# A change to a kernel

A Trainium2 kernel in raw Bass. Each change is traced through the code before it is run; then its result is given, and at the end why.

## The inputs

The reference program's inputs, by name, type and shape:

~~~text
L0_attn_x: float32 [8, 512, 128]
L0_attn_w_qkv: float32 [384, 128]
L0_attn_w_proj: float32 [128, 128]
L0_attn_b_proj: float32 [128]
L0_ffn_gamma: float32 [128]
L0_ffn_beta: float32 [128]
L0_ffn_Wg: float32 [8, 128]
L0_ffn_W1: float32 [8, 128, 512]
L0_ffn_b1: float32 [8, 512]
L0_ffn_W2: float32 [8, 512, 128]
L0_ffn_b2: float32 [8, 128]
L0_c: float32 [8, 128]
L0_wmod: float32 [128, 768]
L1_attn_Wq: float32 [128, 128]
L1_attn_bq: float32 [128]
L1_attn_Wk: float32 [128, 128]
L1_attn_bk: float32 [128]
L1_attn_Wv: float32 [128, 1024]
L1_attn_bv: float32 [1024]
L1_attn_gamma: float32 [128]
L1_attn_beta: float32 [128]
L1_ffn_gate_w: float32 [8, 128]
L1_ffn_expert_w: float32 [8, 128, 128]
L1_c: float32 [8, 128]
L1_wmod: float32 [128, 768]
~~~

## The kernel

This version passes the check below. Parts that the changes do not touch are left out, as marked.

~~~python
import concourse.bass as bass
from concourse import mybir
from contextlib import ExitStack
f32 = mybir.dt.float32
bf16 = mybir.dt.bfloat16
i32 = mybir.dt.int32
ALU = mybir.AluOpType
ACT = mybir.ActivationFunctionType
AX = mybir.AxisListType
P = 128
B, S, D = 8, 512, 128
PAIRS = B // 2
NT = 2 * S // P
QL = S // NT
NC = S // P
EPS = 1e-5
E = 8
F = 512
FC = F // P
H0, DH0 = 16, 8
H1, DH1 = 8, 16
# ... lines 22 to 24 left out
HEADS, GROUPS = B * H1, 2 * B
TILES = 2 * NT + E - 1
# ... lines 27 to 33 stand in the diff
    return range(4 * g, min(4 * g + 4, TILES))
def plan():
    ops, last = {}, {}
    def op(eng, kind, i, j, length, *after, take=None, give=None):
        key = eng, kind, i, j
        deps = [a if len(a) == 2 else (a, 0.0) for a in after if a]
        if (eng, kind) in last:
            deps.append((last[eng, kind], 0.0))
        last[eng, kind] = key
        ops[key] = (length, deps, take, give)
        return key
    def of(eng, kind, i=0, j=0, lag=0.0):
        return ((eng, kind, i, j), lag)
    def ring(ok, eng, kind, i=0, j=0, lag=0.0):
        return of(eng, kind, i, j, lag) if ok else None
    PE, ACT, DVE, POOL, SP = "PE", "ACT", "DVE", "POOL", "SP"
    START = {PE: 7.0, ACT: 7.0, DVE: 9.0, POOL: 9.0, SP: 20.0}
# ... lines 51 to 58 stand in the diff
            op(ACT, "pm", l, k, 1.1, of(PE, "pm", l, k), give=("pm", l, k))
    op(DVE, "ps", 0, 0, 2.7, of(ACT, "pm", 0, 1))
    op(DVE, "ps", 1, 0, 2.0, of(ACT, "pm", 0, 1), ring(True, DVE, "apr"))
# ... lines 62 to 70 stand in the diff
    def own_norm(kind, i, *after):
        op(DVE, kind, i, 0, 2.6, *after)
        op(POOL, kind, i, 0, 1.8, of(DVE, kind, i, lag=.1))
    for i in range(PAIRS):
        own_norm("an1", i, ring(i, DVE, "an2", i - 1))
        op(DVE, "an2", i, 0, 2.2, of(POOL, "an1", i, lag=.1), ring(i, PE, "aot", i - 1), ring(i, DVE, "apr", i - 1))
# ... lines 77 to 83 stand in the diff
            op(PE, "akv", i, j, 1.0, of(ACT, "atr", i), take="pair")
            op(ACT, "akv", i, j, 1.8, of(PE, "akv", i, j), of(DVE, "aph", i), ring(i, PE, "akx", i - 1), give=("akv", i, j))
# ... lines 86 to 115 left out
        for T in range(TILES):
# ... lines 117 to 122 left out
                   ring(q > 1, PE, "bh", (q - 2) // TG, tiles_of((q - 2) % TG)[-1]), take="one")
                op(ACT, "bxt", i, g, .8, of(PE, "bxt", i, g),
                   ring(q > 1, PE, "bh", (q - 2) // TG, tiles_of((q - 2) % TG)[-1]), give=("bxt", i, g))
# ... lines 126 to 140 left out
    for p in range(PAIRS):
# ... lines 142 to 146 left out
        op(PE, "ctr", p, 0, 1.1, of(DVE, "cn4", p), take="pair")
        op(ACT, "ctr", p, 0, 1.5, of(PE, "ctr", p), ring(p, PE, "cpv", 2 * p - 1), ring(p, PE, "cpq", 2 * p - 1), ring(not p, PE, "apr", PAIRS - 1),
# ... lines 149 to 155 stand in the diff
            op(PE, "cpv", b, 0, 1.0, of(ACT, "ctr", p), take="pair")
# ... lines 157 to 163 stand in the diff
            for h in range(H1):
                n, gr = H1 * b + h, 2 * b + h // 4
# ... lines 166 to 182 left out
        for k in range(2):
            op(PE, "fin", p, k, 1.1, of(ACT, "pvo", 4 * p + 3), take="pair")
            op(DVE, "fin", p, k, 1.35, of(PE, "fin", p, k), ring(p, POOL, "fin", p - 1), of(DVE, "bcb", PAIRS - 1),
               give=("fin", p, k))
# ... lines 187 to 194 stand in the diff
        op(PE, "dtr", i, 0, 1.1, of(DVE, "dn2", i), take="pair")
        op(ACT, "dtr", i, 0, 2.0, of(PE, "dtr", i), ring(i > 1, PE, "dx", i - 2, NT - 1), ring(i > 1, PE, "dlg", i - 2), give=("dtr", i, 0))
# ... lines 197 to 206 left out
def arrange(ops, start):
# ... lines 208 to 210 left out
        for d, lag in deps:
# ... lines 212 to 226 left out
    vacant, count, use = {"pair": [0.0] * 2, "one": [0.0] * 3}, {"pair": [0] * 2, "one": [0] * 3}, {}
# ... lines 228 to 230 left out
    for _ in ops:
# ... lines 232 to 240 left out
        length, _, take, give = ops[k]
# ... lines 242 to 251 left out
        for u, lag in users[k]:
# ... lines 253 to 258 left out
        self.eng, self.sem, self.n = eng, sem, 0
    def count(self, ins):
        ins.then_inc(self.sem, 1)
        self.n += 1
# ... lines 263 to 267 left out
def build(nc, io, out):
    ctx = ExitStack()
    with ctx:
        ctx.enter_context(nc.allow_non_contiguous_dma(reason="small weights, laid out by columns once"))
        def sb(name, shape, dt=f32):
            return ctx.enter_context(nc.sbuf_tensor(name, shape, dt))
        def sem(name):
            return ctx.enter_context(nc.semaphore(name))
# ... lines 276 to 278 left out
        X = sb("X", [P, PAIRS * NT, D])
        modb = sb("modb", [P, 2, PAIRS, 4, D])
        identf = sb("identf", [P, P])
        identb = sb("identb", [P, P], bf16)
        mhalf = sb("mhalf", [P, NT])
        scales = sb("scales", [P, NT, 2])
# ... lines 285 to 299 stand in the diff
        dm2 = sb("dm2", [P, 1])
# ... lines 301 to 304 left out
        wa = sb("wa", [P, NT, D])
        xTa = sb("xTa", [P, NT * P])
        bufa = sb("bufa", [P, 6144])
        hb2 = sb("hb2", [P, 2, NT, D])
# ... lines 309 to 323 left out
        class Area:
            def __init__(self, base, size):
                self.base, self.size, self.o = base, size, 0
            def take(self, *shape):
                n = 1
                for k in shape:
                    n *= k
                x = self.base[:, self.o:self.o + n]
                self.o += n
                assert self.o <= self.size, (self.o, self.size)
                if len(shape) == 1:
# ... lines 335 to 341 stand in the diff
        hr = aa.take(2, NC, D)
# ... lines 343 to 354 left out
        ab = Area(bufb[:, :], BUFB)
        hs = ab.take(HR, FC, P)
        xq = ab.take(2, 4 * P)
        ys = ab.take(2, 4, D)
        xg = ab.take(3, 4, D)
# ... lines 360 to 367 stand in the diff
            gw[k] = ab.take(NT, E)
# ... lines 369 to 372 left out
        sq, pm = ab.take(E, E), ab.take(NT, E)
# ... lines 374 to 380 left out
        before, thr = ab.take(E, E), ab.take(24)
        b2_blocks, gates, gatesT = ab.take(NT, D), ab.take(NT, E), ab.take(P)
        ad = Area(bufb[:, :], BUFB)
        exp_raw = ad.take(E, D)
        expT = ad.take(E, D)
        zd = ad.take(NT, D)
        xTd = [ad.take(NT * P) for _ in range(2)]
# ... lines 388 to 394 left out
        stf = stk[:, :, :, :].rearrange("p k h n -> p (k h n)").bitcast(f32)
        cwide = stf[:, 0:1024].rearrange("p (l b q) -> p l b q", l=2, b=B)
# ... lines 397 to 425 stand in the diff
            sem("b_" + n) for n in ("z", "tr", "logits", "exp", "mask", "ranks",
                                    "tile_experts", "slots", "slots_turned", "hidden", "y", "combined", "gates", "gates_turned",
                                    "second_bias", "scattered"))
# ... lines 429 to 444 stand in the diff
            return modb[:, blk, pair, at, :].unsqueeze(1).broadcast_to([P, NT, D])
        def tiles(buf, pair):
            return buf[:, pair * NT:pair * NT + NT, :]
# ... lines 448 to 450 left out
        def psum(kind, i=0, j=0):
            cls, n, _ = USE[kind, i, j]
            return bank(2 * n, 2) if cls == "pair" else bank(4 + n)
        def freed(kind, i=0, j=0):
            cls, n, _ = USE[kind, i, j]
            return free[cls][n]
        def granted(pe, kind, i=0, j=0):
# ... lines 458 to 460 left out
        def emptied(eng, kind, i=0, j=0):
            cls, n, k = USE[kind, i, j]
            eng.wait_ge(free[cls][n], k + 1)
        def tokens4(ps, j):
# ... lines 465 to 502 stand in the diff
                    eng.wait_ge(b_et, i + 1)
# ... lines 504 to 511 stand in the diff
                    if j == 0:
# ... lines 513 to 528 left out
                        .then_inc(ys_out[q % 2], 16)
# ... lines 530 to 539 stand in the diff
                if kind == "cto":
# ... lines 541 to 545 left out
                if kind == "cst":
# ... lines 547 to 551 left out
                    for lo, js in ((0, 3), (3, 2), (5, 1)):
                        eng.dma_start(qst[i % 2][DH1 * lo:DH1 * (lo + js), :, :], rows(0, 0, js)).then_inc(s_in[i % 2], 16)
                    for at, k in enumerate((0, 0, 0, 1, 1, 2)):
                        eng.dma_start(kst[i % 2][DH1 * at:DH1 * at + DH1, :, :], rows(1, k, k + 1))\
# ... lines 556 to 562 stand in the diff
                        eng.dma_start(out[2 * i + bb].rearrange("(h q) d -> q h d", q=QL),
                                      X[QL * bb:QL * (bb + 1), NT * i:NT * (i + 1), :]).then_inc(d_out, 16)
            eng.wait_ge(d_out, 16 * B)
        @block.gpsimd
        def _(p):
# ... lines 568 to 607 left out
            for kind, i, j in ORDER["POOL"]:
# ... lines 609 to 623 left out
                if kind == "pk":
                    own.link(nc.gpsimd.memset(kpat, 0.0))
                    for k in range(2):
                        own.link(nc.gpsimd.affine_select(out=kpat, in_=kpat, compare_op=ALU.not_equal, fill=-1.0, base=-4 * k,
# ... lines 628 to 640 stand in the diff
                    p.wait_ge(a_z, i + 1)
# ... lines 642 to 644 left out
                if kind == "bsc":
                    if j == 0:
                        p.wait_ge(b_pos, i + 1)
                        p.wait_ge(b_z, i + 1)
                        if i == 0:
                            p.wait_ge(zx, 32)
# ... lines 651 to 679 left out
                if kind == "fin":
# ... lines 681 to 683 left out
                    tt(tiles(X, i), tiles(X, i), Fb[:, :, :], ALU.add).then_inc(c_x, 1)
                if kind == "dx":
                    n = NT * i + j
                    emptied(p, "dx", i, j)
                    if i:
                        p.wait_ge(d_x, i)
                    y = prod[:, n % 3]
                    own.link(tt(y[:, 0:4], y[:, 0:4], y[:, 4:8], ALU.add))
                    own.link(tt(y[:, 0:2], y[:, 0:2], y[:, 2:4], ALU.add))
# ... lines 693 to 717 stand in the diff
                    a.wait_ge(a_tr, i + 1)
                    if i:
                        a.wait_ge(a_pr, i)
                    for t in range(2):
                        for bb in range(2):
                            last = nc.scalar.activation(x4a[:, bb, 4 * t:4 * t + 4, :], tokens4(ps, t)[:, bb], ACT.Identity,
                                                        bias=colm[:, 0, 0, 2 * i + bb:2 * i + bb + 1],
                                                        scale=colm[:, 0, 1, 2 * i + bb:2 * i + bb + 1])
                    last.then_inc(freed(*it), 1)
                if kind == "aq":
# ... lines 728 to 730 left out
                    for bb in range(2):
                        a.wait_ge(a_q, 2 * i + bb + 1)
                        nc.scalar.activation(hq_e[:, bb, :], ps[:, S * bb:S * bb + S], ACT.Exp)
                        last = nc.scalar.activation(hr[:, bb].rearrange("p c d -> p (c d)"), ps[:, S * bb:S * bb + S], ACT.Relu)
                    last.then_inc(freed(*it), 1)
                if kind == "akv":
# ... lines 737 to 743 left out
                    nc.scalar.activation(hr[:, j], kv[:, :, 0:D], ACT.Relu).then_inc(freed(*it), 1)
                if kind == "aot":
                    a.wait_ge(a_oT, i + 1)
                    for bb in range(2):
                        last = nc.scalar.copy(oaT.rearrange("p (t b q) -> p b t q", b=2, t=NT)[:, bb],
                                              ps[:, 512 * bb:512 * bb + 512].rearrange("p (t q) -> p t q", t=NT))
# ... lines 750 to 762 stand in the diff
                    nc.scalar.activation(gw["p"], gw["l"], ACT.Exp).then_inc(b_ex, 1)
                if kind == "bgt":
# ... lines 765 to 767 left out
                    nc.scalar.copy(gatesT[0:NT * E, :], ps[0:NT * E, 0:P]).then_inc(freed(*it), 1)
                if kind == "bxt":
                    q, n = TG * i + j, P * len(tiles_of(j))
# ... lines 771 to 778 stand in the diff
                    if n >= HR:
# ... lines 780 to 786 stand in the diff
                    a.wait_ge(b_y, TILES * i + tiles_of(j)[-1] + 1)
                    if q >= 2:
                        a.wait_ge(ys_out[q % 2], 16 * (q // 2))
                    nc.scalar.copy(ys[:, q % 2, 0:m, :], psum("by", i, 4 * j)[:, 0:m * D].rearrange("p (t d) -> p t d", d=D))\
                        .then_inc(freed("by", i, 4 * j), 1)
                if kind == "ctr":
                    a.wait_ge(c_tr, i + 1)
                    if i == 0:
                        a.wait_ge(a_pr, PAIRS)
                    if i:
                        a.wait_ge(c_v, 2 * i)
                        a.wait_ge(c_qk, 4 * i)
# ... lines 799 to 809 stand in the diff
                        a.wait_ge(c_qk, 2 * i + t + 1)
                        nc.scalar.activation(terms[:, t, 0, :], ps[:, 512 * t:512 * t + 512], ACT.Identity,
                                             bias=bqk[:, t:t + 1]).then_inc(c_t1, 1)
                if kind == "mt":
# ... lines 814 to 817 left out
                    nc.scalar.copy(mT[:, i % 2, :], ps.bitcast(bf16)[0:12, 0:S]).then_inc(freed(*it), 1)
# ... lines 819 to 823 left out
                    a.dma_start(qst[b % 2][KS:KM, 4 * h:4 * h + 4, :],
                                mT[:, i % 2, :].unsqueeze(1).broadcast_to([12, 4, S])).then_inc(m_in[i % 2], 16)
                if kind == "ex":
                    if i == 0 and j == 0:
                        a.wait_ge(a_x, PAIRS)
# ... lines 829 to 838 left out
                if kind == "dtr":
# ... lines 840 to 844 left out
                    for t in range(2):
                        for bb in range(2):
                            last = nc.scalar.activation(x4[:, bb, 4 * t:4 * t + 4, :], tokens4(ps, t)[:, bb], ACT.Identity,
                                                        bias=colm[:, 1, 0, 2 * i + bb:2 * i + bb + 1],
                                                        scale=colm[:, 1, 1, 2 * i + bb:2 * i + bb + 1])
                    last.then_inc(freed(*it), 1)
        @block.vector
        def _(v):
# ... lines 853 to 919 left out
            for kind, i, j in ORDER["DVE"]:
                it = kind, i, j
                if it in USE and kind != "bgt":
                    ps = psum(*it)
                if kind == "pc":
                    v.wait_ge(s_mod_c, 1)
                    c4 = ps[:, 0:4 * B].rearrange("p (l j b) -> p l j b", l=2, j=2)
                    own.count(nc.vector.tensor_copy(colm[:, :, 0, :], c4[:, :, 0, :]))
                    nc.vector.tensor_scalar(colm[:, :, 1, :], c4[:, :, 1, :], 1.0, None, ALU.add).then_inc(freed(*it), 1)
                    emptied(v, "pc")
                    nc.vector.tensor_copy(dm2[:, :], half[:, 0:1]).then_inc(s_col, 1)
                if kind == "ps":
# ... lines 932 to 936 left out
                    nc.vector.tensor_copy(dm2[:, :], half[:, 0:1]).then_inc(s_pt, 1)
                if kind == "pvw":
                    v.wait_ge(ld["v"], 32)
# ... lines 940 to 946 stand in the diff
                        v.wait_ge(a_oT, i)
                    normalise("an1", i, tiles(X, i), za, a_z)
# ... lines 949 to 970 left out
                if kind == "anm":
# ... lines 972 to 980 left out
                    last.then_inc(freed(*it), 1)
                if kind == "apr":
                    xt = tiles(X, i)
                    v.wait_ge(s_pt, 1)
                    v.wait_ge(a_pr, i + 1)
                    tt(za, ps.rearrange("p (t d) -> p t d", t=NT), modrow(0, i, 2), ALU.mult).then_inc(freed(*it), 1)
# ... lines 987 to 989 left out
                if kind == "bn1":
                    v.wait_ge(a_x, i + 1)
                    own_stats(kind, i, tiles(X, i))
# ... lines 993 to 998 stand in the diff
                    own.link(tt(h, h, modrow(0, i, 4), ALU.mult))
# ... lines 1000 to 1006 left out
                if kind == "blm":
# ... lines 1008 to 1014 left out
                    tt(g["l"], lg, over_experts(g["m"]), ALU.subtract).then_inc(freed("blg", i), 1)
# ... lines 1016 to 1126 left out
                if kind == "fin":
                    if i:
                        v.wait_ge(c_x, i)
                    if i == 0:
                        v.wait_ge(b_cb, PAIRS)
# ... lines 1132 to 1134 left out
                    for hh in range(4):
                        last = tt(Fb[:, 4 * j + hh, :].rearrange("p (r k) -> p r k", r=8), t[:, :, hh, 0:DH1],
# ... lines 1137 to 1145 stand in the diff
                if kind == "dn2":
                    if i:
                        v.wait_ge(d_tr, i)
                    normalise("dn1", i, tiles(X, i), zd, d_z)
                if kind == "dlg":
                    v.wait_ge(d_lg, i + 1)
                    lg = ps[:, 0:NT * E].rearrange("p (t e) -> p t e", t=NT)
                    own.link(nc.vector.tensor_reduce(md, lg, axis=AX.X, op=ALU.max))
                    tt(wd_, lg, over_experts(md), ALU.is_ge).then_inc(freed(*it), 1)
# ... lines 1155 to 1158 left out
                if kind == "dx":
                    n = NT * i + j
                    v.wait_ge(d_mm, n + 1)
                    if n >= 3:
                        v.wait_ge(d_sum, n - 2)
                    tt(prod[:, n % 3], ps.rearrange("p (e d) -> p e d", e=E),
                       ohd[i % 2][:, j, :].unsqueeze(2).broadcast_to([P, E, D]), ALU.mult).then_inc(freed(*it), 1)
                if kind == "ds":
                    xt = tiles(X, i)
                    v.wait_ge(d_sum, NT * (i + 1))
                    own.link(tt(accd, accd, modrow(1, i, 5), ALU.mult))
                    tt(xt, xt, accd, ALU.add).then_inc(d_x, 1)
        @block.tensor
        def _(pe):
            pe.wait_ge(consts, 1)
            for kind, i, j in ORDER["PE"]:
                it = kind, i, j
# ... lines 1176 to 1178 left out
                if kind == "pc":
                    pe.wait_ge(ld["mod"], 32)
                    pe.wait_ge(s_wx, 1)
                    for l, js in enumerate(((0, 1), (3, 4))):
                        for k, m in enumerate(js):
# ... lines 1184 to 1194 stand in the diff
                        o = ps[:, 512 * (r % 2):512 * (r % 2) + 512]
                        if i == 0:
                            last = nc.tensor.matmul(o, lhs, wmod[:, 0, 2 * D:6 * D], start=True, stop=True)
                        else:
# ... lines 1199 to 1207 stand in the diff
                        last = nc.tensor.transpose(ps[:, P * t:P * t + P], za[:, t, :], identf[:, :])
# ... lines 1209 to 1215 stand in the diff
                            .then_inc(a_q, 1)
                if kind == "akv":
# ... lines 1218 to 1222 left out
                if kind == "akx":
                    for bb in range(2):
                        pe.wait_ge(a_pk, 2 * i + bb + 1)
# ... lines 1226 to 1249 left out
                if kind == "btr":
                    pe.wait_ge(b_z, i + 1)
                    for t in range(NT):
# ... lines 1253 to 1262 stand in the diff
                    if i == 0:
# ... lines 1264 to 1272 left out
                if kind == "bgt":
                    pe.wait_ge(b_gt, i + 1)
                    nc.tensor.transpose(ps[0:NT * E, 0:P], gates.rearrange("p t e -> p (t e)"), identf[:, :]).then_inc(b_gT, 1)
                if kind == "bgb":
                    if i == 0:
                        pe.wait_ge(ld["b2"], 16 * NT)
# ... lines 1279 to 1284 left out
                if kind == "bxt":
                    q = TG * i + j
                    pe.wait_ge(x_in[q % 3], 16 * (q // 3 + 1))
                    for t in range(len(tiles_of(j))):
                        last = nc.tensor.transpose(ps[:, P * t:P * t + P], xg[:, q % 3, t, :], identf[:, :])
                    last.then_inc(b_xt, 1)
# ... lines 1291 to 1308 stand in the diff
                    pe.wait_ge(c_z, i + 1)
                    for t in range(NT):
                        last = nc.tensor.transpose(ps[:, P * t:P * t + P], Hb[:, t, :], identf[:, :])
                    last.then_inc(c_tr, 1)
# ... lines 1313 to 1318 stand in the diff
                        nc.tensor.matmul(ps[:, S * t:S * t + S], wqkv1[:, t, :], xTcb, start=True, stop=True).then_inc(c_qk, 1)
# ... lines 1320 to 1357 left out
                if kind == "fin":
                    pe.wait_ge(c_ot, 4 * (i + 1))
                    for r in range(8):
# ... lines 1361 to 1371 stand in the diff
                        last = nc.tensor.transpose(ps[:, P * t:P * t + P], zd[:, t, :], identf[:, :])
                    last.then_inc(d_tr, 1)
# ... lines 1374 to 1395 stand in the diff
    from concourse import mybir as _mybir
# ... lines 1397 to 1404 stand in the diff
    build(nc, io, out)
    r = _run(nc, [arrays], core_ids=[0])
    return r.results[0]["out_0_dram"]
~~~

## The check

Each version is built for the chip and then run in the instruction-level simulator with its race detector on. The run must end, and the outputs must be finite and agree with the reference within bounds. A version can fail by a data race, a semaphore race, a deadlock, NaN or inf, wrong values, a read of memory that it has not written, or a refusal by the build. The simulator fills memory that was never written with NaN and refuses most reads of bytes that still belong to an earlier tile.

## Change 1, to the kernel above

~~~diff
--- before.py
+++ after.py
@@ -27,7 +27,8 @@
 TG = (TILES + 3) // 4
 HR = 6
 WR = 5
-W1ROW, W2ROW = F + FC, FC * D
+W2AT = F + FC
+ROW = W2AT + FC * D
 PR = 2
 BUFB = 17920
 def tiles_of(g):
@@ -51,8 +52,6 @@
     op(SP, "ldv", 0, 0, 15.0)
     op(PE, "pc", 0, 0, 1.9, take="pair")
     op(DVE, "pc", 0, 0, .5, of(PE, "pc"), give=("pc", 0, 0))
-    op(PE, "pw", 0, 0, 1.1, take="pair")
-    op(ACT, "pw", 0, 0, .6, of(PE, "pw"), give=("pw", 0, 0))
     for l in range(2):
         for k in range(2):
             op(PE, "pm", l, k, 3.4, of(DVE, "pc"), ring(l, DVE, "apr"), take="pair")
@@ -62,9 +61,6 @@
     op(DVE, "ps", 2, 0, 4.3, of(ACT, "pm", 1, 1), ring(True, DVE, "apr", 1))
     op(DVE, "pvw", 0, 0, 2.4, of(SP, "ldv", lag=10.0), ring(True, DVE, "apr", 1))
     op(POOL, "pk", 0, 0, 8.0, ring(True, POOL, "anx"))
-    op(POOL, "pb", 0, 0, 2.0, ring(True, POOL, "anx"))
-    op(PE, "pb", 0, 0, .6, of(POOL, "pb"), take="pair")
-    op(ACT, "pb", 0, 0, .3, of(PE, "pb"), give=("pb", 0, 0))
     def norm(kind, i, *after):
         op(DVE, kind, i, 0, 1.7, *after)
         op(POOL, kind, i, 0, 3.5, of(DVE, kind, i))
@@ -77,7 +73,7 @@
         op(POOL, "anx", i, 0, 3.0, of(DVE, "an2", i), of(DVE, "ps", 0), ring(i, POOL, "anx", i - 1))
         op(PE, "atr", i, 0, 1.1, of(DVE, "an2", i), take="pair")
         op(ACT, "atr", i, 0, 2.0, of(PE, "atr", i), of(DVE, "pc"), ring(i, PE, "apr", i - 1), give=("atr", i, 0))
-        op(PE, "aq", i, 0, 1.8, of(ACT, "atr", i), of(ACT, "pw"), take="pair")
+        op(PE, "aq", i, 0, 1.8, of(ACT, "atr", i), take="pair")
         op(ACT, "aq", i, 0, 2.4, of(PE, "aq", i), ring(i, PE, "anm", i - 1, 1), ring(i, DVE, "apk", i - 1, 1), give=("aq", i, 0))
         op(DVE, "aph", i, 0, 1.35, of(ACT, "aq", i))
         for j in range(2):
@@ -149,7 +145,7 @@
            give=("ctr", p, 0))
         for b in (2 * p, 2 * p + 1):
             op(PE, "cpq", b, 0, 1.8, of(ACT, "ctr", p), ring(not b, DVE, "pvw"), take="pair")
-            op(ACT, "cpq", b, 0, 1.4, of(PE, "cpq", b), of(ACT, "pb"), ring(b, SP, "cto", b - 1, lag=4.5))
+            op(ACT, "cpq", b, 0, 1.4, of(PE, "cpq", b), ring(b, SP, "cto", b - 1, lag=4.5))
             op(DVE, "cpq", b, 0, 1.5, of(ACT, "cpq", b), ring(b, POOL, "cpt", b - 1), ring(not b, SP, "ckp", lag=4.0),
                give=("cpq", b, 0))
             op(POOL, "cpt", b, 0, 3.3, of(DVE, "cpq", b), ring(b, SP, "cto", b - 1, lag=4.5))
@@ -157,7 +153,7 @@
             op(DVE, "cpv", b, 0, .8, of(PE, "cpv", b), ring(b > 2, PE, "pv", 2 * b - 5, NC - 1), ring(b == 2, DVE, "blm", PAIRS - 1),
                give=("cpv", b, 0))
             if not b:
-                op(SP, "ckp", 0, 0, 1.0, of(DVE, "bcb", 0), of(DVE, "pvw"), of(ACT, "pb"), of(DVE, "ps", 2), of(POOL, "pk"))
+                op(SP, "ckp", 0, 0, 1.0, of(DVE, "bcb", 0), of(DVE, "pvw"), of(DVE, "ps", 2), of(POOL, "pk"))
             op(SP, "cto", b, 0, .6, of(POOL, "cpt", b), ring(b, SP, "cst", b - 1, lag=8.0))
             op(SP, "cst", b, 0, 4.0, of(SP, "cto", b, lag=4.5), ring(b > 1, PE, "s2", 4 * (2 * b - 3) + NC - 1, 3),
                ring(not b, SP, "ckp"))
@@ -187,8 +183,7 @@
         op(POOL, "fin", p, 0, 4.9, of(DVE, "fin", p, 1))
         if p == 0:
             op(SP, "dl", 0, 0, .6, of(DVE, "bcb", PAIRS - 1))
-            op(PE, "dw", 0, 0, 1.1, of(SP, "dl", lag=6.0), take="pair")
-            op(DVE, "dw", 0, 0, 1.3, of(PE, "dw"), give=("dw", 0, 0))
+            op(DVE, "dw", 0, 0, 1.3, of(SP, "dl", lag=6.0))
         i = p
         norm("dn1", i, of(POOL, "fin", i), ring(i, DVE, "dn2", i - 1))
         op(DVE, "dn2", i, 0, 2.2, of(POOL, "dn1", i), ring(i, PE, "dtr", i - 1))
@@ -285,15 +280,10 @@
         half = sb("half", [P, NT])
         epst = sb("epst", [P, NT])
         prio = sb("prio", [P, E])
-        wgT = sb("wgT", [P, E])
-        gateT = sb("gateT", [P, E])
         colm = sb("colm", [P, 2, 2, B])
-        gam0 = sb("gam0", [P, 1])
-        bet0 = sb("bet0", [P, 1])
-        gam1 = sb("gam1", [P, 1])
-        bet1 = sb("bet1", [P, 1])
-        bqk_raw = sb("bqk_raw", [P, 2])
-        bqk = sb("bqk", [P, 2])
+        cols = sb("cols", [P, 2 * E + 6])
+        wgT, gateT, bqk = cols[:, 0:E], cols[:, E:2 * E], cols[:, 2 * E + 4:2 * E + 6]
+        gam0, bet0, gam1, bet1 = (cols[:, 2 * E + k:2 * E + k + 1] for k in range(4))
         wqkv1 = sb("wqkv1", [P, 3, D])
         bv1 = sb("bv1", [P, D])
         rd1 = sb("rd1", [P, 2, 8, 4])
@@ -335,7 +325,7 @@
                     return x
                 names = "abcdef"[:len(shape)]
                 return x.rearrange("p (%s) -> p %s" % (" ".join(names), " ".join(names)), **dict(zip(names, shape)))
-        wqkv_raw, wproj_raw, wqkvT, wprojT = wa[:, 0:3, :], wa[:, 3, :], wa[:, 4:7, :], wa[:, 7, :]
+        wqkvT, wprojT = wa[:, 4:7, :], wa[:, 7, :]
         aa = Area(bufa[:, :], 6144)
         k_e = aa.take(2, NC, D)
         hq_e = aa.take(2, S)
@@ -360,8 +350,7 @@
         yt = ab.take(2, NT, D)
         z2 = ab.take(NT, D)
         xTl = vv[:, 2].rearrange("p c h d -> p (c h d)")
-        w1s = ab.take(WR, W1ROW)
-        w2s = ab.take(WR, W2ROW)
+        ws = ab.take(WR, ROW)
         gw = {}
         at = ab.o
         for k in ("l", "p", "p2", "w", "oh1", "oh2"):
@@ -397,29 +386,25 @@
         wmod = stf[:, 1024:1024 + 1536].rearrange("p (l n) -> p l n", l=2)
         wv_raw = stf[:, 3072:4096].rearrange("p (o j) -> p o j", j=8)
         bv_raw = stf[:, 4096:5120].rearrange("p (o j) -> p o j", j=8)
-        wqk_raw = stf[:, 5120:5376].rearrange("p (t d) -> p t d", t=2)
-        identp = stf[:, 5376:5504]
-        zero = stf[:, 5504:5632]
-        cT, cs = (stf[:, 5632 + 16 * k:5648 + 16 * k].rearrange("p (l b) -> p l b", l=2) for k in range(2))
+        cT, cs = (stf[:, 5120 + 16 * k:5136 + 16 * k].rearrange("p (l b) -> p l b", l=2) for k in range(2))
+        zero = hb2[:, :, :, :].rearrange("p k t d -> p (k t d)")[:, 0:TILES * D // 2]
         hb = [stf[:, 6144:6144 + NT * D].rearrange("p (t d) -> p t d", t=NT), hb2[:, 0], hb2[:, 1], wa[:, :, :]]
         kpat = rest[0:12, :, :].rearrange("p t n -> p (t n)").bitcast(bf16).rearrange("p (h n) -> p h n", h=4)
         scr = yt[:, :, :, :].rearrange("p k t d -> p (k t d)")
         def dram(name, shape, dt=f32):
             return nc.dram_tensor(name, shape, dt, kind="Internal").ap()
-        w1d, w2d = dram("first_weights", [E, P, W1ROW]), dram("second_weights", [E, P, W2ROW])
         xs = [dram(f"slots_in{k}", [TILES * P, D]) for k in range(2)]
         yd = [dram(f"slots_out{k}", [TILES * P, D]) for k in range(2)]
         split = dram("split", [2, 3, P, S], bf16)
         own_v, own_p = sem("own_v"), sem("own_p")
-        ld = {k: sem("ld_" + k) for k in ("c", "mod", "w0", "wg", "w1", "v", "bc", "wd", "e", "b2")}
+        ld = {k: sem("ld_" + k) for k in ("c", "mod", "w0", "cols", "w1", "v", "bc", "e", "b2")}
         ldx = [sem(f"ld_x{k}") for k in range(PAIRS)]
         consts, s_kp, zx = sem("consts"), sem("pattern_made"), sem("slots_zeroed")
         stats_ready = {k: sem("stats_ready_" + k) for k in NORMS}
         rstd_ready = {k: sem("rstd_ready_" + k) for k in NORMS}
         free = {"pair": [sem(f"banks{k}_free") for k in range(2)], "one": [sem(f"bank{k}_free") for k in range(3)]}
-        (s_silu, s_wx, s_wT, s_mod, s_col, s_mod_c, s_pt, s_pv, s_wq, s_bq) = (
-            sem(n) for n in ("silu_exp", "c_wide", "weights_turned", "mod_in_psum", "mod_cols", "mod_cols_in_psum", "mod_done",
-                             "v_weights", "wq_in_place", "bias_turned"))
+        s_silu, s_wx, s_mod, s_col, s_mod_c, s_pt, s_pv = (
+            sem(n) for n in ("silu_exp", "c_wide", "mod_in_psum", "mod_cols", "mod_cols_in_psum", "mod_done", "v_weights"))
         (a_z, a_tr, a_q, a_pq, a_kv, a_pk, a_kvx, a_num, a_oT, a_pr, a_xb, a_x) = (
             sem("a_" + n) for n in ("z", "tr", "q", "phi_q", "kv", "phi_k", "kvx", "num", "oT", "proj", "biased", "x"))
         (b_z, b_tr, b_lg, b_ex, b_mask, b_rank, b_et, b_pos, b_xt, b_mm, b_y, b_cb, b_gt, b_gT, b_gb, sc_out) = (
@@ -429,16 +414,15 @@
         ga_in = [sem(f"b_gathered{k}") for k in range(4)]
         ys_out = [sem(f"b_y_stored{k}") for k in range(2)]
         x_in = [sem(f"b_slots_in{k}") for k in range(3)]
-        w1_in = [sem(f"b_first_weights_in{k}") for k in range(WR)]
-        w2_in = [sem(f"b_second_weights_in{k}") for k in range(WR)]
+        w_in = [sem(f"b_weights_in{k}") for k in range(WR)]
         (c_n2, c_h, c_z, c_tr, c_qk, c_v, c_t1, c_T, c_s1, c_mx, c_mt, c_s2x, c_pv, c_ot, c_fT, c_x, k_in) = (
             sem("c_" + n) for n in ("first_norm", "modulated", "z", "tr", "qk", "v", "term1", "terms", "scores",
                                     "maxsplit", "maxT", "scoresT", "pv", "out", "outT", "x", "pattern_in"))
         t_out = sem("c_terms_out")
         s_in = [sem(f"c_stacks_in{k}") for k in range(2)]
         m_in = [sem(f"c_max_in{k}") for k in range(2)]
-        d_z, d_wT, d_tr, d_lg, d_mm, d_sum, d_x, d_out = (
-            sem("d_" + n) for n in ("z", "weights_turned", "tr", "logits", "expert", "summed", "x", "out"))
+        d_z, d_w, d_tr, d_lg, d_mm, d_sum, d_x, d_out = (
+            sem("d_" + n) for n in ("z", "weights_made", "tr", "logits", "expert", "summed", "x", "out"))
         block = ctx.enter_context(nc.Block())
         def modrow(blk, pair, j):
             at = {(0, 2): 0, (0, 3): 1, (0, 4): 2, (0, 5): 3, (1, 0): 0, (1, 1): 1, (1, 2): 2, (1, 5): 3}[blk, j]
@@ -465,38 +449,23 @@
             return ps[:, 512 * j:512 * j + 512].rearrange("p (t b q) -> p b t q", t=4, b=2)
         @block.sync
         def _(eng):
-            for l, k in enumerate(("L0_c", "L1_c")):
-                eng.dma_start(cT[:, l, :], io[k].rearrange("b d -> d b")).then_inc(ld["c"], 16)
             def load_x(pair):
-                for bb in range(2):
-                    eng.dma_start(X[QL * bb:QL * (bb + 1), NT * pair:NT * (pair + 1), :],
-                                  io["L0_attn_x"][2 * pair + bb].rearrange("(h q) d -> q h d", q=QL)).then_inc(ldx[pair], 16)
+                eng.dma_start(tiles(X, pair), io["x"][pair]).then_inc(ldx[pair], 16)
             load_x(0)
             for l, k in enumerate(("L0_wmod", "L1_wmod")):
                 eng.dma_start(wmod[:, l, :], io[k]).then_inc(ld["mod"], 16)
+            eng.dma_start(cols[:, :], io["cols"]).then_inc(ld["cols"], 16)
             for pair in range(1, PAIRS):
                 load_x(pair)
-            eng.dma_start(wgT[:, :], io["L0_ffn_Wg"].rearrange("e d -> d e")).then_inc(ld["wg"], 16)
-            for t, k in ((gam0, "L0_ffn_gamma"), (bet0, "L0_ffn_beta"), (gam1, "L1_attn_gamma"), (bet1, "L1_attn_beta")):
-                eng.dma_start(t[:, :], io[k].unsqueeze(1)).then_inc(ld["wg"], 16)
-            eng.dma_start(w1d[:, :, 0:F], io["L0_ffn_W1"]).then_inc(ld["wd"], 16)
-            for c in range(FC):
-                eng.dma_start(w2d[:, :, D * c:D * c + D], io["L0_ffn_W2"][:, P * c:P * c + P, :]).then_inc(ld["wd"], 16)
-                eng.dma_start(w1d[:, :, F + c:F + c + 1], io["L0_ffn_b1"][:, P * c:P * c + P].unsqueeze(2))\
-                   .then_inc(ld["wd"], 16)
             eng.wait_ge(consts, 2)
+            for k in range(2):
+                eng.dma_start(xs[k].rearrange("(p t) d -> p (t d)", p=P).rearrange("p (h n) -> p h n", h=2),
+                              zero.unsqueeze(1).broadcast_to([P, 2, TILES * D // 2])).then_inc(zx, 16)
+            eng.dma_start(stf[:, 4096:5120], io["L1_attn_bv"].unsqueeze(0).broadcast_to([P, 8 * D])).then_inc(ld["v"], 16)
+            eng.dma_start(stf[:, 3072:4096], io["L1_attn_Wv"]).then_inc(ld["v"], 16)
+            eng.dma_start(wqkv1[:, 0:2, :], io["qk"]).then_inc(ld["w1"], 16)
             for t in range(NT):
                 eng.dma_start(b2_blocks[E * t:E * t + E, t, :], io["L0_ffn_b2"]).then_inc(ld["b2"], 16)
-            for k in range(2):
-                eng.dma_start(xs[k].rearrange("(t p) d -> p t d", p=P),
-                              zero.unsqueeze(1).broadcast_to([P, TILES, D])).then_inc(zx, 16)
-            eng.dma_start(gateT[:, :], io["L1_ffn_gate_w"].rearrange("e d -> d e")).then_inc(ld["wg"], 16)
-            for t, k in enumerate("qk"):
-                eng.dma_start(wqk_raw[:, t, :], io["L1_attn_W" + k]).then_inc(ld["w1"], 16)
-                eng.dma_start(bqk_raw[:, t:t + 1], io["L1_attn_b" + k].unsqueeze(1)).then_inc(ld["w1"], 16)
-            eng.dma_start(stf[:, 4096:5120], io["L1_attn_bv"].unsqueeze(0).broadcast_to([P, 8 * D])).then_inc(ld["v"], 16)
-            eng.dma_start(stf[:, 3072:4096], io["L1_attn_Wv"]).then_inc(ld["v"], 16)
-            eng.wait_ge(ld["wd"], 16 * (1 + 2 * FC))
             def tile_weights(n):
                 i, T = divmod(n, TILES)
                 if T == 0:
@@ -504,8 +473,7 @@
                 if n >= WR:
                     eng.wait_ge(b_y, n - WR + 1)
                 e = eng.value_load(et[i][0:1, T:T + 1], min_val=0, max_val=E - 1)
-                eng.dma_start(w1s[:, n % WR, :], w1d[bass.ds(e, 1)].rearrange("e p n -> p (e n)")).then_inc(w1_in[n % WR], 16)
-                eng.dma_start(w2s[:, n % WR, :], w2d[bass.ds(e, 1)].rearrange("e p n -> p (e n)")).then_inc(w2_in[n % WR], 16)
+                eng.dma_start(ws[:, n % WR, :], io["experts"][bass.ds(e, 1)].rearrange("e p n -> p (e n)")).then_inc(w_in[n % WR], 16)
             for kind, i, j in ORDER["SP"]:
                 if kind == "bxl":
                     q = TG * i + j
@@ -530,10 +498,8 @@
                 if kind == "ckp":
                     eng.wait_ge(b_cb, 1)
                     eng.wait_ge(s_pv, 1)
-                    eng.wait_ge(s_bq, 1)
                     eng.wait_ge(s_pt, 3)
                     eng.wait_ge(s_kp, 1)
-                    eng.wait_ge(zx, 32)
                     for k in range(2):
                         for g in range(2):
                             eng.dma_start(kst[k][KS:KM, 4 * g:4 * g + 4, :], kpat).then_inc(k_in, 16)
@@ -556,7 +522,7 @@
                             .then_inc(s_in[i % 2], 16)
                 if kind == "dl":
                     eng.wait_ge(b_cb, PAIRS)
-                    eng.dma_start(exp_raw, io["L1_ffn_expert_w"].rearrange("e f h -> f e h")).then_inc(ld["e"], 16)
+                    eng.dma_start(exp_raw, io["last_experts"]).then_inc(ld["e"], 16)
                 if kind == "dst":
                     eng.wait_ge(d_x, i + 1)
                     for bb in range(2):
@@ -628,13 +594,6 @@
                                                          pattern=[[-1, 4], [0, S]], channel_multiplier=1))
                     nc.gpsimd.affine_select(out=kpat, in_=kpat, compare_op=ALU.not_equal, fill=-1.0, base=-8,
                                             pattern=[[-1, 4], [0, S]], channel_multiplier=1).then_inc(s_kp, 1)
-                if kind == "pb":
-                    p.wait_ge(ld["w1"], 64)
-                    for t in range(2):
-                        own.count(nc.gpsimd.tensor_copy(wqkv1[:, t, :].rearrange("p (i h) -> p h i", h=H1),
-                                                        wqk_raw[:, t, :].rearrange("p (h i) -> p h i", h=H1)))
-                    nc.gpsimd.tensor_copy(identp.rearrange("p (i h) -> p h i", h=H1),
-                                          identf[:, :].rearrange("p (h i) -> p h i", h=H1)).then_inc(s_wq, 1)
                 if kind == "anx":
                     p.wait_ge(s_pt, 1)
                     p.wait_ge(ld["bc"], 16)
@@ -693,25 +652,19 @@
                     tt(accd[:, j, :], y[:, 0], y[:, 1], ALU.add).then_inc(d_sum, 1)
         @block.scalar
         def _(a):
-            a.dma_start(wqkv_raw, io["L0_attn_w_qkv"].rearrange("(t p) d -> p t d", p=P)).then_inc(ld["w0"], 16)
-            a.dma_start(wproj_raw, io["L0_attn_w_proj"]).then_inc(ld["w0"], 16)
-            a.wait_ge(ld["c"], 32)
+            a.dma_start(cT, io["c"]).then_inc(ld["c"], 16)
+            a.dma_start(wa[:, 4:8, :], io["qkv_proj"]).then_inc(ld["w0"], 16)
+            a.wait_ge(ld["c"], 16)
             nc.scalar.activation(cs[:, :, :], cT[:, :, :], ACT.Exp, scale=-1.0).then_inc(s_silu, 1)
             a.dma_start(bproj, io["L0_attn_b_proj"].unsqueeze(0).broadcast_to([P, D])).then_inc(ld["bc"], 16)
             for kind, i, j in ORDER["ACT"]:
                 it = kind, i, j
-                if kind in ("pw", "pm", "pb", "atr", "aq", "akv", "aot", "btr", "ctr", "cpq", "mt", "dtr", "bxt", "bh", "bgt"):
+                if kind in ("pm", "atr", "aq", "akv", "aot", "btr", "ctr", "cpq", "mt", "dtr", "bxt", "bh", "bgt"):
                     ps = psum(*it)
-                if kind == "pw":
-                    a.wait_ge(s_wT, 1)
-                    nc.scalar.copy(wa[:, 4:8, :].rearrange("p t d -> p (t d)"), ps[:, 0:4 * D]).then_inc(freed(*it), 1)
                 if kind == "pm":
                     a.wait_ge(s_mod, 2 * i + j + 1)
                     nc.scalar.copy(modb[:, i, 2 * j:2 * j + 2].rearrange("p r j d -> p r (j d)"),
                                    ps.rearrange("p (r n) -> p r n", r=2)).then_inc(freed(*it), 1)
-                if kind == "pb":
-                    a.wait_ge(s_bq, 1)
-                    nc.scalar.copy(bqk[:, :], ps[:, 0:2]).then_inc(freed(*it), 1)
                 if kind == "atr":
                     if i == 0:
                         a.wait_ge(s_col, 1)
@@ -750,13 +703,13 @@
                     last.then_inc(freed(*it), 1)
                 if kind == "btr":
                     if i == 0:
-                        a.wait_ge(ld["wg"], 96)
+                        a.wait_ge(ld["cols"], 16)
                     if i:
                         a.wait_ge(b_lg, i)
                     a.wait_ge(b_tr, i + 1)
                     for t in range(2):
                         last = nc.scalar.activation(xTl[:, 512 * t:512 * t + 512], ps[:, 512 * t:512 * t + 512], ACT.Identity,
-                                                    bias=bet0[:, :], scale=gam0[:, :])
+                                                    bias=bet0, scale=gam0)
                     last.then_inc(freed(*it), 1)
                 if kind == "blg":
                     emptied(a, "blg", i)
@@ -771,8 +724,8 @@
                     a.wait_ge(b_xt, q + 1)
                     if q >= 2:
                         a.wait_ge(b_mm, TILES * ((q - 2) // TG) + min(4 * ((q - 2) % TG) + 4, TILES))
-                    nc.scalar.activation(xq[:, q % 2, 0:n], ps[:, 0:n], ACT.Identity, bias=bet0[:, :],
-                                         scale=gam0[:, :]).then_inc(freed(*it), 1)
+                    nc.scalar.activation(xq[:, q % 2, 0:n], ps[:, 0:n], ACT.Identity, bias=bet0,
+                                         scale=gam0).then_inc(freed(*it), 1)
                 if kind == "bh":
                     n = TILES * i + j
                     a.wait_ge(b_mm, n + 1)
@@ -780,7 +733,7 @@
                         a.wait_ge(b_y, n - HR + 1)
                     for fc in range(FC):
                         last = nc.scalar.activation(hs[:, n % HR, fc, :], ps[:, P * fc:P * fc + P],
-                                                    ACT.Gelu_apprx_tanh, bias=w1s[:, n % WR, F + fc:F + fc + 1])
+                                                    ACT.Gelu_apprx_tanh, bias=ws[:, n % WR, F + fc:F + fc + 1])
                     last.then_inc(freed(*it), 1)
                 if kind == "by":
                     q, m = TG * i + j, len(tiles_of(j))
@@ -799,11 +752,9 @@
                     x4 = xTc[:, :].rearrange("p (b t q) -> p b t q", b=2, t=NT)
                     for t in range(2):
                         last = nc.scalar.activation(x4[:, :, 4 * t:4 * t + 4, :], tokens4(ps, t), ACT.Identity,
-                                                    bias=bet1[:, :], scale=gam1[:, :])
+                                                    bias=bet1, scale=gam1)
                     last.then_inc(freed(*it), 1)
                 if kind == "cpq":
-                    if i == 0:
-                        emptied(a, "pb")
                     if i:
                         a.wait_ge(t_out, 16 * i)
                     for t in range(2):
@@ -940,7 +891,7 @@
                     own.count(nc.vector.tensor_reduce(wqkv1[:, 2, :], wv_raw, axis=AX.X, op=ALU.add))
                     nc.vector.tensor_reduce(bv1[:, :], bv_raw, axis=AX.X, op=ALU.add).then_inc(s_pv, 1)
                 if kind == "an1":
-                    v.wait_ge(ldx[i], 32)
+                    v.wait_ge(ldx[i], 16)
                     own_stats(kind, i, tiles(X, i))
                 if kind == "an2":
                     if i:
@@ -993,6 +944,8 @@
                 if kind == "bn2":
                     if i == PAIRS - 1:
                         v.wait_ge(a_pr, PAIRS)
+                    if i == 1:
+                        v.wait_ge(zx, 32)
                     h = hb[i]
                     normalise("bn1", i, tiles(X, i), h, None)
                     v.wait_ge(s_pt, 1)
@@ -1137,9 +1090,8 @@
                                   rd1[:, j, :, hh].unsqueeze(2).broadcast_to([P, 8, DH1]), ALU.mult)
                     last.then_inc(freed(*it), 1)
                 if kind == "dw":
-                    v.wait_ge(d_wT, 1)
-                    tt(expT, ps.rearrange("p (e d) -> p e d", e=E), identf[:, :].unsqueeze(1).broadcast_to([P, E, D]),
-                       ALU.add).then_inc(freed(*it), 1)
+                    v.wait_ge(ld["e"], 16)
+                    tt(expT, exp_raw, identf[:, :].unsqueeze(1).broadcast_to([P, E, D]), ALU.add).then_inc(d_w, 1)
                 if kind == "dn1":
                     v.wait_ge(c_x, i + 1)
                     stats(kind, i, tiles(X, i))
@@ -1184,11 +1136,6 @@
                             last = nc.tensor.matmul(ps[:, 16 * l + 8 * k:16 * l + 8 * k + 8], wmod[:, l, D * m:D * m + D],
                                                     cs[:, l, :], start=True, stop=True)
                     last.then_inc(s_mod_c, 1)
-                if kind == "pw":
-                    pe.wait_ge(ld["w0"], 32)
-                    for t in range(4):
-                        last = nc.tensor.transpose(ps[:, D * t:D * t + D], wa[:, t, :], identf[:, :])
-                    last.then_inc(s_wT, 1)
                 if kind == "pm":
                     for r in (2 * j, 2 * j + 1):
                         lhs = cwide[:, i, 2 * r:2 * r + 2, :].rearrange("p b q -> p (b q)")
@@ -1199,9 +1146,6 @@
                             nc.tensor.matmul(o[:, 0:3 * D], lhs, wmod[:, 1, 0:3 * D], start=True, stop=True)
                             last = nc.tensor.matmul(o[:, 3 * D:4 * D], lhs, wmod[:, 1, 5 * D:6 * D], start=True, stop=True)
                     last.then_inc(s_mod, 1)
-                if kind == "pb":
-                    pe.wait_ge(s_wq, 1)
-                    nc.tensor.matmul(ps[:, 0:2], identp, bqk_raw[:, :], start=True, stop=True).then_inc(s_bq, 1)
                 if kind == "atr":
                     pe.wait_ge(a_z, i + 1)
                     for t in range(NT):
@@ -1209,7 +1153,7 @@
                     last.then_inc(a_tr, 1)
                 if kind == "aq":
                     if i == 0:
-                        emptied(pe, "pw")
+                        pe.wait_ge(ld["w0"], 16)
                     emptied(pe, "atr", i)
                     for bb in range(2):
                         nc.tensor.matmul(ps[:, S * bb:S * bb + S], wqkvT[:, 0, :], xTab[:, bb, :], start=True, stop=True)\
@@ -1253,10 +1197,10 @@
                         last = nc.tensor.transpose(ps[:, P * t:P * t + P], z2[:, t, :], identf[:, :])
                     last.then_inc(b_tr, 1)
                 if kind == "blg":
-                    pe.wait_ge(ld["wg"], 96)
+                    pe.wait_ge(ld["cols"], 16)
                     emptied(pe, "btr", i)
                     for t in range(NT):
-                        last = nc.tensor.matmul(ps[:, E * t:E * t + E], xTl[:, P * t:P * t + P], wgT[:, :],
+                        last = nc.tensor.matmul(ps[:, E * t:E * t + E], xTl[:, P * t:P * t + P], wgT,
                                                 start=True, stop=True)
                     last.then_inc(b_lg, 1)
                 if kind == "brk":
@@ -1291,18 +1235,17 @@
                 if kind == "bh":
                     q, n, x = TG * i + j // 4, TILES * i + j, j % 4
                     emptied(pe, "bxt", i, j // 4)
-                    pe.wait_ge(w1_in[n % WR], 16 * (n // WR + 1))
+                    pe.wait_ge(w_in[n % WR], 16 * (n // WR + 1))
                     for fc in range(FC):
-                        last = nc.tensor.matmul(ps[:, P * fc:P * fc + P], w1s[:, n % WR, P * fc:P * fc + P],
+                        last = nc.tensor.matmul(ps[:, P * fc:P * fc + P], ws[:, n % WR, P * fc:P * fc + P],
                                                 xq[:, q % 2, P * x:P * x + P], start=True, stop=True)
                     last.then_inc(b_mm, 1)
                 if kind == "by":
                     n, x = TILES * i + j, j % 4
                     y = psum("by", i, j - x)[:, P * x:P * x + P]
                     emptied(pe, "bh", i, j)
-                    pe.wait_ge(w2_in[n % WR], 16 * (n // WR + 1))
                     for fc in range(FC):
-                        last = nc.tensor.matmul(y, hs[:, n % HR, fc, :], w2s[:, n % WR, D * fc:D * fc + D],
+                        last = nc.tensor.matmul(y, hs[:, n % HR, fc, :], ws[:, n % WR, W2AT + D * fc:W2AT + D * fc + D],
                                                 start=(fc == 0), stop=(fc == FC - 1))
                     last.then_inc(b_y, 1)
                 if kind == "ctr":
@@ -1313,6 +1256,7 @@
                 if kind in ("cpq", "cpv"):
                     xTcb = xTc[:, :].rearrange("p (b n) -> p b n", b=2)[:, i % 2, :]
                     pe.wait_ge(s_pv, 1)
+                    pe.wait_ge(ld["w1"], 16)
                     emptied(pe, "ctr", i // 2)
                 if kind == "cpq":
                     for t in range(2):
@@ -1361,11 +1305,6 @@
                         last = nc.tensor.transpose(ps[:, P * r:P * r + P], OT[:, j, r].rearrange("p b q -> p (b q)"),
                                                    identf[:, :])
                     last.then_inc(c_fT, 1)
-                if kind == "dw":
-                    pe.wait_ge(ld["e"], 16)
-                    for e in range(E):
-                        last = nc.tensor.transpose(ps[:, D * e:D * e + D], exp_raw[:, e, :], identf[:, :])
-                    last.then_inc(d_wT, 1)
                 if kind == "dtr":
                     pe.wait_ge(d_z, i + 1)
                     for t in range(NT):
@@ -1374,22 +1313,36 @@
                 if kind == "dlg":
                     emptied(pe, "dtr", i)
                     for t in range(NT):
-                        last = nc.tensor.matmul(ps[:, E * t:E * t + E], xTd[i % 2][:, P * t:P * t + P], gateT[:, :],
+                        last = nc.tensor.matmul(ps[:, E * t:E * t + E], xTd[i % 2][:, P * t:P * t + P], gateT,
                                                 start=True, stop=True)
                     last.then_inc(d_lg, 1)
                 if kind == "dx":
                     emptied(pe, "dtr", i)
                     if i == 0 and j == 0:
-                        emptied(pe, "dw")
+                        pe.wait_ge(d_w, 1)
                     for e2 in range(2):
                         last = nc.tensor.matmul(ps[:, 512 * e2:512 * e2 + 512], xTd[i % 2][:, P * j:P * j + P],
                                                 expT[:, 4 * e2:4 * e2 + 4, :].rearrange("p e d -> p (e d)"),
                                                 start=True, stop=True)
                     last.then_inc(d_mm, 1)
-_INS = ['L0_attn_x', 'L0_attn_w_qkv', 'L0_attn_w_proj', 'L0_attn_b_proj', 'L0_ffn_gamma', 'L0_ffn_beta', 'L0_ffn_Wg',
-        'L0_ffn_W1', 'L0_ffn_b1', 'L0_ffn_W2', 'L0_ffn_b2', 'L0_c', 'L0_wmod', 'L1_attn_Wq', 'L1_attn_bq', 'L1_attn_Wk',
-        'L1_attn_bk', 'L1_attn_Wv', 'L1_attn_bv', 'L1_attn_gamma', 'L1_attn_beta', 'L1_ffn_gate_w', 'L1_ffn_expert_w',
-        'L1_c', 'L1_wmod']
+_ASIS = ["L0_attn_b_proj", "L0_ffn_b2", "L0_wmod", "L1_attn_bv", "L1_attn_Wv", "L1_wmod"]
+def laid_out(np, a):
+    def per_head(w):
+        return w.reshape(w.shape[:-1] + (H1, DH1)).swapaxes(-1, -2).reshape(w.shape)
+    r = {k: a[k] for k in _ASIS}
+    r["x"] = a["L0_attn_x"].reshape(PAIRS, 2, NT, QL, D).transpose(0, 1, 3, 2, 4).reshape(PAIRS, P, NT, D)
+    r["c"] = np.stack([a["L0_c"].T, a["L1_c"].T], 1)
+    r["qkv_proj"] = np.concatenate([a["L0_attn_w_qkv"].reshape(3, D, D), a["L0_attn_w_proj"][None]]).transpose(2, 0, 1)
+    r["qk"] = np.stack([per_head(a["L1_attn_Wq"]), per_head(a["L1_attn_Wk"])], 1)
+    r["cols"] = np.concatenate(
+        [a["L0_ffn_Wg"].T, a["L1_ffn_gate_w"].T]
+        + [a[k][:, None] for k in ("L0_ffn_gamma", "L0_ffn_beta", "L1_attn_gamma", "L1_attn_beta")]
+        + [per_head(a[k])[:, None] for k in ("L1_attn_bq", "L1_attn_bk")], 1)
+    r["experts"] = np.concatenate(
+        [a["L0_ffn_W1"], a["L0_ffn_b1"].reshape(E, FC, P).transpose(0, 2, 1),
+         a["L0_ffn_W2"].reshape(E, FC, P, D).transpose(0, 2, 1, 3).reshape(E, P, FC * D)], 2)
+    r["last_experts"] = a["L1_ffn_expert_w"].transpose(2, 0, 1)
+    return r
 def kernel(**inputs):
     import numpy as _np
     import concourse.bacc as _bacc
@@ -1397,8 +1350,8 @@
     from concourse.bass_utils import run_bass_kernel_spmd as _run
     nc = _bacc.Bacc("TRN2", target_bir_lowering=False, num_devices=1)
     arrays, io = {}, {}
-    for name in _INS:
-        a = _np.ascontiguousarray(inputs[name])
+    for name, a in laid_out(_np, inputs).items():
+        a = _np.ascontiguousarray(a)
         arrays[f"in_{name}_dram"] = a
         io[name] = nc.dram_tensor(f"in_{name}_dram", a.shape, _mybir.dt.from_np(a.dtype), kind="ExternalInput").ap()
     out = nc.dram_tensor("out_0_dram", (B, S, D), _mybir.dt.float32, kind="ExternalOutput").ap()
~~~

### Trace

1. Inventory, in diff order.
- Constants: `W1ROW`, `W2ROW` become `W2AT`, `ROW`.
- Plan: "pw" and "pb" leave all engines, "dw" leaves PE, and their dependencies go.
- SBUF: eight small tensors fold into `cols`; `wa[:, 0:4]` has no raw weights; `w1s`, `w2s` become `ws`; `cT`, `cs` move in `stf`; `zero` moves to `hb2` and widens.
- DRAM: `w1d`, `w2d` go.
- Semaphores: "wg", "wd", `s_wT`, `s_wq`, `s_bq`, `d_wT`, `w1_in`, `w2_in` go; "cols", `d_w`, `w_in` come.
- SP: loads are reordered and reshaped; expert weights take one DMA; `zx` leaves "ckp".
- Pool: "pb" goes. ACT: issues `cT` and `wa[:, 4:8]`, and its waits change.
- DVE: `ldx` 16, a `zx` wait in "bn2", and "dw" from `exp_raw`.
- PE: waits on "w0", "w1", "cols", `w_in`, `d_w`.
- Host: `laid_out` prepares the inputs.

2. Sizes. F = 512 and FC = 4, so W2AT = 516 and ROW = 1028. The old areas took 5*516 + 5*512 = 5140 words; `ws` takes 5*1028 = 5140. Every later `ab.take` keeps its offset. `cols` has 2*8 + 6 = 22 columns: 0:8, 8:16, four single columns 16 to 19, then 20:22. `cT` is 5120:5136 and `cs` 5136:5152, beyond `bv_raw` (ending at 5120) and below `hb[0]` at 6144. No overlap.

3. Are the host layouts equal to the on-chip ones? X: reshape (4, 2, 8, 64, 128), transpose (0,1,3,2,4), gives partition 64*bb + q and tile h, as the old "(h q) d -> q h d" load did. c: the stack of two [128, 8] arrays on axis 1 is [128, 2, 8]. qkv_proj: (4, p, d) becomes (d, t, p), which is what four transposes of `wa[:, t, :]` gave in `wa[:, 4:8]`.
Experts: b1 goes (E, 4, 128) to (E, 128, 4), at columns 516-4 = 512 to 515, matching `F + fc`. W2 chunk c sits at 516 + 128*c, as "by" reads. Last experts: (e,f,h) to (h,e,f), the result of the removed transposes.

4. Is the head permutation in the right direction? The removed Pool copy put in[h*16+i] at out[i*8+h]. `per_head` reshapes to (8, 16), swaps, and flattens as i*8+h. Bias: `identp` column i*8+h had its one at row h*16+i, so the product was b[h*16+i], again the same value. The directions agree.

5. The zero source. TILES = 16+7 = 23; `TILES * D // 2` = 1472, within the 2048 words of `hb2`. `xs[k]` has 2944 rows; "(p t)" gives t = 23 and a row of 2944 = 2*1472. Source [128, 2, 1472] equals the destination shape. Together the partitions cover all rows. The memset of `zero` is in left-out lines; SP still waits `consts` 2 before using that same name.

6. Can `hb[1]` or `hb[2]` overwrite zeros while the DMAs read them? `hb[1]` covers words 0 to 1023, `hb[2]` 1024 to 2047. DVE "bn2" at i = 1 runs `v.wait_ge(zx, 32)` before `normalise` writes h. Two DMAs add 16 each, so 32 needs both. `op` chains equal kinds on an engine, so i = 2 follows on DVE. The DMA completion also orders the earlier fill. i = 0 uses `stf` and i = 3 uses `wa`. The removed `zx` wait in "ckp" protected the old `zero` inside `stk`, where `zero` no longer lives.

7. Weight ring. For n = 0 to 4 no reuse wait; n = 5 waits `b_y` 1, n = 45 waits 41. Slot 0 is read by PE "bh" 0, ACT "bh" 0 as bias, and PE "by" 0. PE "by" waits for "bh" to be emptied by ACT, whose increment follows the bias reads, and then adds to `b_y`. All three readers are therefore done. Does "by" lack its own weight wait? PE "bh" for the same n waited `w_in[n % 5]` at 16*(n//5+1): 16 for n = 0, 32 for n = 5. "by" waits for ACT's answer to that "bh", so it comes after. One DMA carries both halves. The next increment of that semaphore needs `b_y`, so no two fills mix. The "wd" wait guarded only the DRAM staging copies, now replaced by an input.

8. `wa[:, 4:8]` and "c". ACT issues each as one DMA; "c" waits 16, and "aq" i = 0 waits "w0" 16 where it waited for the "pw" copy. The first printed read of `wqkvT` is there; "akv" i = 0 follows through "atr" and "aq" by the plan's times only, and its own waits are left out. `ORDER` puts PE "aq" at the same readiness as "akv" (both need ACT "atr").

9. Could "akv" be placed ahead of "aq" at i = 0, now without a "w0" wait? In the plan PE "aq" needs only ACT "atr", as does "akv"; "aq" is added first, and ACT "akv" needs "aph", which hangs on "aq". Before, "aq" could also be held back by "pw", with the risk greater. The priority in `arrange` is left out; the longer chain behind "aq" supports it coming first. A small doubt remains.

10. `cols`. ACT "btr" i = 0 waits "cols" 16 before its first `bet0`; "bxt", "ctr" and "cpq" follow on ACT, so `bqk` is covered. PE "blg" waits 16 before `wgT`; `gateT` in "dlg" is later on PE. `wqkv1[:, 0:2]` comes from one DMA, and both "cpq" and "cpv" wait "w1" 16. `wqkv1[:, 2]` keeps `s_pv`. [P, 1] slices remain legal as bias and scale.

11. `ldx[i]` gets one DMA and "an1" waits 16. "v" gets two, wait 32; "mod" two, wait 32. Any waiter in left-out lines on "c" or `ldx` at 32 is not visible.

12. "dw". SP "dl" waits `b_cb` 4, then loads `exp_raw`; DVE waits "e" 16, writes `expT` with both inputs in SBUF starting at partition 0, and adds to `d_w`. PE "dx" (0,0) waits `d_w` 1. `expT` lies at words 1024 to 2047 of `bufb`, old `hs`; its PE readers finished before the combine behind `b_cb`, and DVE inherits that through SP. "dw" is not in USE, so no psum lookup occurs.

13. Could removed bank uses hang? "pw", "pb" and "dw" lose both take and give, so USE recounts consistently, and no printed `emptied` names them. New waits on "w0", "w1" and "cols" rest on DMAs before any work dependency; `zx` needs only `consts`.

14. Forecast: the riskiest new access is the `zero` area shared with `hb[1]` and `hb[2]`, closed by `v.wait_ge(zx, 32)`. Layouts agree value by value, and each removed wait has a replacement or no remaining object. Residual doubt lies in step 9's order and the left-out waiters. A pass is expected.

Verdict before the run: it passes the check (chance of passing: 87 in 100).

### Result

The version passed the check.

## Why change 1 passed

A near version deadlocked:

~~~text
DeadlockException: Deadlock detected!
simulate(): machine quiescent with 28 timeline(s) still parked — deadlock:
  core 0 I-1739: parked on SemWait { wait: SyncWait { sync_type: semaphore, id: 118, ant_name: Some("stats_ready_an1"), wait_mode: sem_ge_imm, wait_value: Some(1), wait_reg: None }, receive_overhead_ns: 35 }
  core 0 I-2678: parked on SemWait { wait: SyncWait { sync_type: semaphore, id: 137, ant_name: Some("mod_in_psum"), wait_mode: sem_ge_imm, wait_value: Some(2), wait_reg: None }, receive_overhead_ns: 8 }
[cut]
~~~

From that version to this one:

~~~diff
--- before.py
+++ after.py
@@ -892,5 +892,5 @@
                     nc.vector.tensor_reduce(bv1[:, :], bv_raw, axis=AX.X, op=ALU.add).then_inc(s_pv, 1)
                 if kind == "an1":
-                    v.wait_ge(ldx[i], 32)
+                    v.wait_ge(ldx[i], 16)
                     own_stats(kind, i, tiles(X, i))
                 if kind == "an2":
~~~

The easiest place to break was a count. Each `load_x(pair)` now issues one DMA, `eng.dma_start(tiles(X, pair), io["x"][pair]).then_inc(ldx[pair], 16)`, where two stood before, so `ldx[pair]` can only reach 16. `v.wait_ge(ldx[i], 16)` in "an1" matches it. This rule comes from the code; the Trainium skill's DMA page adds that the full 16 means all the data has landed.

The near version kept 32 there. DVE could never pass "an1" for pair 0, so `own_stats` did not run. The message shows a wait for `stats_ready_an1` at 1, which fits directly. The wait for `mod_in_psum` at 2 is ACT "pm" at (0, 1). Likely PE stands, in queue order, behind work that needs DVE; the cut message does not name that link.

The other counts agree: "c", "cols", "w0", "w1" and "e" have one DMA and a wait of 16; "mod", "v" and `zx` have two and 32. The fresh overlap, `zero` in `hb2`, is closed by `v.wait_ge(zx, 32)` at i = 1, before `hb[1]`, and later `hb[2]`, are written. In the ring, one DMA fills both halves of `ws`, and the `b_y` wait guards reuse. What a chip does is not run.

The trace in hindsight. The forecast was right. Step 11 decided it: one DMA on `ldx[i]`, wait 16. Steps 6 and 7 close the zero area and the weight ring.

One false claim, in step 13: the new waits on "w0", "w1" and "cols" "rest on DMAs before any work dependency". The "w1" DMA stands after `eng.wait_ge(consts, 2)` on SP; the other two do not. It does no harm, since the `zx` DMAs pass the same wait.

Step 9 rested on the left-out priority in `arrange`, and steps 5, 8 and 11 touched left-out lines. The pass settles, for the simulator, that no hidden wait asks more of "c" or `ldx` than arrives, and that the "w0" order and the fill of `zero` gave no fault.

To carry over. When several DMAs on one semaphore are merged into one, recount the increments and compare every wait on it; a wait left at 32 with a single increment of 16 parks its engine for ever.
